# Conditioned token mixing, squared-ReLU feed-forward with gated latent path and normalisation

A Trainium2 kernel in raw Bass, and a series of changes to it. Each change is traced through the code, then its result is given.

The kernel derives per-batch mixing weights from a small conditioning MLP, mixes the tokens of `x` with them, and runs a feed-forward product with squared ReLU, a latent path and a gated routed path before normalising. It works on four blocks of four 128-row tiles: on Tensor, block 0 has its own prologue, blocks 1 and 2 run in a `Fori` loop, and the last block is written out separately. Sync issues loads and stores, Tensor runs matmuls into eight PSUM banks, Scalar makes most high parts of split operands and the activations, Vector makes low parts, the high part of the squares and most sums, and GpSimd helps with mixing and deviations. Large products use a high part and a low part of each operand, three matmuls per chunk. Order between engines comes from explicit semaphores attached to the producing instructions, and counts grow with the block number.

## The inputs

The reference program's inputs, by name, type and shape:

~~~text
x: float32 [64, 32, 512]
cond_128: float32 [64, 128]
L0_cond_W0: float32 [128, 128]
L0_cond_b0: float32 [128]
L0_cond_W1: float32 [128, 128]
L0_cond_b1: float32 [128]
L0_cond_W2: float32 [128, 8]
L0_cond_b2: float32 [8]
L0_cond_weight: float32 [8, 32, 32, 1]
L0_cond_bias_k: float32 [8, 32]
L0_ffn_gate_w: float32 [512, 8]
L0_ffn_up_w: float32 [512, 1024]
L0_ffn_down_w: float32 [1024, 512]
L0_ffn_fc1_w: float32 [512, 256]
L0_ffn_fc2_w: float32 [256, 512]
L0_ffn_expert_w: float32 [256, 256]
L0_ffn_ln_gamma: float32 [512]
L0_ffn_ln_beta: float32 [512]
~~~

## The kernel

This version passes the check below. Parts that the changes do not touch are left out, as marked.

~~~python
import concourse.bass as bass
from concourse import mybir
from contextlib import ExitStack
def adaln_ffn_kernel(
    nc: bass.Bass,
    x: bass.AP,
    mlp: bass.AP,
    kernels: bass.AP,
    latents: bass.AP,
    experts: bass.AP,
    up_w: bass.AP,
    down_w: bass.AP,
    affine: bass.AP,
    out: bass.AP,
):
    fp32 = mybir.dt.float32
    f32r = mybir.dt.float32r
    ALU = mybir.AluOpType
    ACT = mybir.ActivationFunctionType
    AX = mybir.AxisListType
    NB, C, HID = x.shape
    D = mlp.shape[0]
    K = mlp.shape[1] - NB - 2 * D - 2
    LO, K2 = slice(0, K), 2 * K
    ONE_BITS = 0x3F800000
    INT = up_w.shape[1]
    LAT = experts.shape[0]
    NE = latents.shape[1] - LAT
    P = 128
    G = P // C
    NT = NB // G
    TB = 4
    TOK = TB * P
    NBLK = NT // TB
    HC, IC, LC = HID // P, INT // P, LAT // P
    FIRST, REST = slice(0, LAT + HID // 2), slice(LAT + HID // 2, LAT + HID)
    EPS = 1e-5
    WB = 4
    UP_COLS = [(0, 1), (1, 1), (2, 2), (4, 2), (6, 2)]
    DNC = IC // 4
    UP_BANK = [m % WB for m in range(IC)]
    LAT_BANK = [0, 1]
    GATE_BANK = 2
    MIX_BANK = [3, 5, 7, 0]
# ... lines 45 to 52 left out
    aggb_dram = nc.dram_tensor("aggb_dram", (NB * C,), fp32).ap()
    ctx = ExitStack()
    with ctx:
        def sb(name, shape, dt=fp32):
            return ctx.enter_context(nc.sbuf_tensor(name, shape, dt))
        def sem(name):
            return ctx.enter_context(nc.semaphore(name))
# ... lines 60 to 134 left out
        att_bias = y_buf[0:K2, 0, 0:TOK]
        aggb_rows = sb("aggb_rows", [NB, C])
        h_sum = [h_full[:, 0, :], h_full[:, 1, :], experts_sb[:, 0, 0:TOK], experts_sb[:, 1, 0:TOK]]
        gate_rows = sb("gate_rows", [P, TB, C])
# ... lines 139 to 144 left out
        ps = ctx.enter_context(nc.psum_tensor("ps", [P, 8, TOK], fp32))
        H1 = ps[:, 4, 0:2 * NB].rearrange("p (a b) -> p a b", a=2)
        H2 = ps[:, 4, 2 * NB:4 * NB].rearrange("p (a b) -> p a b", a=2)
        LOGIT = ps[0:NB, 2, 0:K]
        ATT_T = ps[0:K2, 4, 256:256 + NB]
        ATT_P = ps[:, 1, 0:NT * K].rearrange("p (t k) -> p t k", k=K)
        WEIGHT_T = ps[:, 5, 0:K * C]
        IDLE = ps[:, 0, 0:2 * P].rearrange("p (a n) -> p a n", a=2)
        GATE = ps[:, GATE_BANK, 0:P].rearrange("p (t r) -> p t r", t=TB)
        FIRST_BIAS = ps[:, 1, :]
        AGGB_ROWS = ps[0:NB, 0, 2 * P:2 * P + C]
        Q = [ps[:, 6, :], ps[:, 7, :]]
        SPREAD = ps[:, 3, 0:P]
        LAST = slice((TB - 1) * P, TB * P)
        lat_scaled = relu_sq[:, :, 0:P]
        def shared(t):
            return ps[:, 4 + t % 2, :]
        def routed(t):
            return ps[:, 6 + t % 2, :]
        def last_shared(half):
            return [shared(TB - 1), ps[:, LAT_BANK[0], :]][half][:, 0:HID // 2]
        mlp_loaded = [sem(f"mlp_loaded{i}") for i in range(2)]
        weight_loaded = sem("weight_loaded")
        bias_loaded = sem("bias_loaded")
        experts_loaded = [sem(f"experts_loaded{i}") for i in range(LC + 1)]
        b2_loaded = sem("b2_loaded")
        x_loaded = sem("x_loaded")
        first_x_loaded = sem("first_x_loaded")
        up_loaded = [sem(f"up_loaded{i}") for i in range(len(UP_COLS))]
# ... lines 174 to 200 left out
        attP_done = sem("attP_done")
        attP_copied = sem("attP_copied")
        first_terms_ready = sem("first_terms_ready")
        first_agg_ready = sem("first_agg_ready")
        next_terms_ready = sem("next_terms_ready")
# ... lines 206 to 211 left out
        attb_lo_ready = sem("attb_lo_ready")
        rows_done = sem("rows_done")
        rows_copied = sem("rows_copied")
        rows_stored = sem("rows_stored")
        aggb_loaded = sem("aggb_loaded")
        mix0_act = sem("mix0_act")
        mix0_dve = sem("mix0_dve")
        mix0_pool = sem("mix0_pool")
        up_hi_ready = sem("up_hi_ready")
        up_lo_ready = sem("up_lo_ready")
        fc1_hi_ready = sem("fc1_hi_ready")
        fc1_lo_ready = sem("fc1_lo_ready")
# ... lines 224 to 230 left out
        bias_copied = sem("bias_copied")
        h_hi_ready = sem("h_hi_ready")
        h_lo_ready = sem("h_lo_ready")
        up_done = sem("up_done")
        relu_done = sem("relu_done")
# ... lines 236 to 251 left out
        spread_copied = sem("spread_copied")
        lat_scaled_ready = sem("lat_scaled_ready")
        last_hi_ready = sem("last_hi_ready")
        last_lo_ready = sem("last_lo_ready")
        stats_done = sem("stats_done")
        eps_added = sem("eps_added")
        mv_done = sem("mv_done")
        rstd_done = sem("rstd_done")
        gamma_done = sem("gamma_done")
        final_done = sem("final_done")
        xbeta_ready = sem("xbeta_ready")
        def wait_past(eng, semaphore, value):
            if not (isinstance(value, int) and value == 0):
                eng.wait_ge(semaphore, value)
        block = ctx.enter_context(nc.Block())
        @block.sync
        def _(sp):
            sp.dma_start(mlp_sb[:, 0:NB + D], mlp[:, 0:NB + D]).then_inc(mlp_loaded[0], 16)
            sp.dma_start(b2_rows[:, :], kernels[0, C * C + C:C * C + C + K].partition_broadcast(NB)
                         ).then_inc(b2_loaded, 16)
            for m in range(LC):
                sp.dma_start(experts_sb[:, m, FIRST], experts_v[:, m, FIRST]).then_inc(experts_loaded[m], 16)
            sp.dma_start(experts_sb[:, :, REST], experts_v[:, :, REST]).then_inc(experts_loaded[LC], 16)
            sp.dma_start(x_cur[:, 0:2, :], x_v[:, 0:2, :]).then_inc(first_x_loaded, 16)
            sp.dma_start(x_cur[:, 2:TB, :], x_v[:, 2:TB, :]).then_inc(x_loaded, 16)
            for i, (m, n) in enumerate(UP_COLS):
                cols = slice(m * P, (m + n) * P)
                sp.dma_start(up_raw[:, :, cols], up_v[:, :, cols]).then_inc(up_loaded[i], 16)
            sp.wait_ge(rows_copied, 1)
            sp.dma_start(aggb_dram.rearrange("(b o) -> b o", o=C), aggb_rows[:, :]).then_inc(rows_stored, 16)
            sp.dma_start(latents_sb[:, :, :], latents_v).then_inc(latents_loaded, 16)
            sp.dma_start(affine_sb[:, :, :], affine.partition_broadcast(P)).then_inc(affine_loaded, 16)
            sp.wait_ge(rows_stored, 16)
            sp.dma_start(agg_b[:, TOK:], aggb_dram[TOK:].partition_broadcast(P)).then_inc(aggb_loaded, 16)
            sp.wait_ge(up_hi_ready, IC)
            sp.wait_ge(up_lo_ready, IC)
            for i in range(4):
                sp.dma_start(down_raw[:, i * DNC:(i + 1) * DNC, :],
                             down_v[:, i * DNC:(i + 1) * DNC, :]).then_inc(down_loaded[i], 16)
            def load_next_x(b):
                sp.wait_ge(mix_done, HC * (b + 1))
                sp.wait_ge(xbeta_ready, b + 1)
                sp.dma_start(x_cur[:, :, :], x_v[:, bass.ds((b + 1) * TB, TB), :]).then_inc(x_loaded, 16)
            def store_block(b, tiles=TB):
                for t in range(tiles):
                    sp.wait_ge(final_done, TB * b + t + 1)
                    sp.dma_start(out_v[:, bass.ds(b * TB + t, 1), :],
                                 out_buf[:, t:t + 1, :]).then_inc(stored[t], 16)
            with sp.Fori(0, NBLK - 1) as b:
                load_next_x(b)
                store_block(b)
            store_block(NBLK - 1, TB - 1)
            for half in (0, 1):
                cols = slice(half * HID // 2, (half + 1) * HID // 2)
                sp.wait_ge(final_done, NT + half)
                sp.dma_start(out_v[:, NT - 1:NT, cols], out_buf[:, TB - 1:TB, cols]).then_inc(stored[TB - 1], 16)
            for t in range(TB - 1):
                sp.wait_ge(stored[t], 16 * NBLK)
            sp.wait_ge(stored[TB - 1], 16 * (NBLK + 1))
        @block.gpsimd
        def _(pool):
# ... lines 313 to 340 left out
            def next_mix(b):
                pool.wait_ge(mix_done, HC * (b + 1))
                pool.wait_ge(xbeta_ready, b + 1)
                pool.wait_ge(next_agg_ready, b + 1)
                for g in range(G):
                    if g > 0:
                        pool.wait_ge(mix_ready, G * b + g)
                    r = slice(g * C, (g + 1) * C)
                    nc.gpsimd.tensor_copy(mix[r, :, r], agg[r, bass.ds((b + 1) * TB, TB), :]).then_inc(mix_ready, 1)
            def x_plus_beta(b):
                pool.wait_ge(x_loaded, 16 * (b + 1))
                pool.wait_ge(final_done, TB * b)
                nc.gpsimd.tensor_tensor(x_beta, x_cur[:, :, :],
                                        beta_b.unsqueeze(1).to_broadcast([P, TB, HID]),
                                        ALU.add).then_inc(xbeta_ready, 1)
            def inverse_deviations(b):
                for t in range(TB):
                    pool.wait_ge(mv_done, 2 * (TB * b + t + 1))
                    nc.gpsimd.tensor_tensor(rstd[:, :], mv[:, 1:2], half[:, :], ALU.pow).then_inc(rstd_done, 1)
# ... lines 360 to 371 left out
        def _(act):
# ... lines 373 to 391 left out
            act.wait_ge(attT_done, 1)
            nc.scalar.copy(att_T[:, :], ATT_T).then_inc(attT_copied, 1)
            def split_up(i):
                m, n = UP_COLS[i]
                cols = slice(m * P, (m + n) * P)
                act.wait_ge(up_loaded[i], 16)
                nc.scalar.copy(up_hi[:, :, cols], up_raw[:, :, cols]).then_inc(up_hi_ready, n)
            def q_high(lc):
                act.wait_ge(q_done, lc + 1)
                nc.scalar.copy(q_hi[:, lc, :], Q[lc]).then_inc(q_hi_ready, 1)
            def mix_high(b):
                for c in range(HC):
                    act.wait_ge(h_ready, HC * (b - 1) + c + 1)
                    nc.scalar.copy(h_hi[:, c, :], h_sum[c]).then_inc(h_hi_ready, 1)
            def first_mix_high(c):
                act.wait_ge(h_kept, c + 1)
                nc.scalar.copy(h_hi[:, c, :], h_sum[c]).then_inc(h_hi_ready, 1)
            def bias_high(part):
                cols = slice(part * TOK // 2, (part + 1) * TOK // 2)
                act.wait_ge(attb_ready, part + 1)
                nc.scalar.copy(bias_parts[:, cols], att_bias[:, cols]).then_inc(attb_hi_ready[part], 1)
            def first_mix_tiles(pair):
                act.wait_ge(first_agg_ready, pair + 1)
                for g in ((0, 1, 2), (0, 1))[pair]:
                    r = slice(g * C, (g + 1) * C)
                    ts = slice(2 * pair, 2 * pair + 2)
                    nc.scalar.copy(mix[r, ts, r], agg[r, ts, :]).then_inc(mix0_act, 1)
            act.wait_ge(const_ready, 4)
            bias_high(0)
            first_mix_tiles(0)
            bias_high(1)
            first_mix_tiles(1)
            act.wait_ge(first_terms_ready, 2)
            nc.scalar.copy(att_P[:, :, :], ATT_P).then_inc(attP_copied, 1)
            split_up(0)
            act.wait_ge(bias_spread, 1)
            nc.scalar.copy(agg_b[:, 0:TOK], FIRST_BIAS).then_inc(bias_copied, 1)
            act.wait_ge(rows_done, 1)
            nc.scalar.copy(aggb_rows[:, :], AGGB_ROWS).then_inc(rows_copied, 1)
            split_up(1)
            for c in range(HC):
                first_mix_high(c)
            for i in range(2, len(UP_COLS)):
                split_up(i)
            act.wait_ge(latents_loaded, 16)
            nc.scalar.copy(fc1_hi[:, :, :], fc1_raw).then_inc(fc1_hi_ready, 1)
            def relu_square(b, m):
                act.wait_ge(up_done, IC * b + m + 1)
                wait_past(act, sq_lo_ready, IC * b + max(m - 1, 0))
                nc.scalar.activation(relu_sq[:, m % 2, :], ps[:, UP_BANK[m], :], ACT.Relu).then_inc(relu_done, 1)
                act.wait_ge(relu_done, IC * b + m + 1)
                nc.scalar.activation(relu_sq[:, m % 2, :], relu_sq[:, m % 2, :], ACT.Square).then_inc(square_done, 1)
            def latent_gate(b):
                for lc in range(LC):
                    act.wait_ge(lat_done, LC * b + lc + 1)
                    nc.scalar.copy(lat_hi[:, lc, :], ps[:, LAT_BANK[lc], :]).then_inc(lat_hi_ready, 1)
                act.wait_ge(gate_done, G * (b + 1))
                nc.scalar.copy(gate_rows[:, :, :], GATE).then_inc(gate_copied, 1)
            def scale_routed(b, tiles=TB):
                act.wait_ge(top2_done, b + 1)
                for t in range(tiles):
                    act.wait_ge(routed_done, TB * b + t + 1)
                    wait_past(act, final_done, TB * b + max(t - 1, 0))
                    nc.scalar.mul(y_buf[:, t % 2, :], routed(t), top2[:, t:t + 1]).then_inc(scaled_done, 1)
            def down_high(i):
                ks = slice(i * DNC, (i + 1) * DNC)
                act.wait_ge(down_loaded[i], 16)
                nc.scalar.copy(down_hi[:, ks, :], down_raw[:, ks, :]).then_inc(down_hi_ready, 1)
            for m in range(IC):
                relu_square(0, m)
# ... lines 462 to 481 left out
            act.wait_ge(spread_done, 1)
            nc.scalar.copy(spread_sb, SPREAD).then_inc(spread_copied, 1)
            for lc in range(LC):
                act.wait_ge(lat_scaled_ready, lc + 1)
                nc.scalar.copy(lat_hi[:, lc, LAST], lat_scaled[:, lc, :]).then_inc(last_hi_ready, 1)
            scale_routed(NBLK - 1, TB - 1)
        @block.vector
        def _(dve):
# ... lines 490 to 512 left out
            dve.wait_ge(logit_ready, 1)
            nc.vector.tensor_reduce(neg_max[:, :], logit_sb[:, :], AX.X, ALU.max, negate=True).then_inc(max_done, 1)
            dve.wait_ge(exp_done, 1)
            nc.vector.reciprocal(exp_inv[:, :], exp_sum[:, :]).then_inc(inv_done, 1)
# ... lines 517 to 527 left out
            for pair in (0, 1):
                ts = slice(2 * pair, 2 * pair + 2)
                nc.vector.tensor_tensor(
                    first_terms[:, ts, :, :], weight_T[:, :, :].unsqueeze(1).to_broadcast([P, 2, C, K]),
                    ATT_P[:, ts, :].unsqueeze(2).to_broadcast([P, 2, C, K]), ALU.mult).then_inc(first_terms_ready, 1)
                dve.wait_ge(first_terms_ready, pair + 1)
                nc.vector.tensor_reduce(agg[:, ts, :], first_terms[:, ts, :, :], AX.X, ALU.add
                                        ).then_inc(first_agg_ready, 1)
            def split_up(m, n=1):
                cols = slice(m * P, (m + n) * P)
                dve.wait_ge(up_hi_ready, m + n)
                nc.vector.tensor_tensor(up_lo[:, :, cols], up_raw[:, :, cols],
                                        up_hi[:, :, cols].bitcast(fp32), ALU.subtract).then_inc(up_lo_ready, n)
            def q_low(lc):
                dve.wait_ge(q_hi_ready, lc + 1)
                nc.vector.tensor_tensor(q_lo[:, lc, :], Q[lc], q_hi[:, lc, :].bitcast(fp32),
                                        ALU.subtract).then_inc(q_lo_ready, 1)
            def mix_bias(b, c):
                dve.wait_ge(mix_done, HC * b + c + 1)
                nc.vector.tensor_tensor(h_sum[c], ps[:, MIX_BANK[c], :],
                                        agg_b[:, bass.ds(b * TOK, TOK)], ALU.add).then_inc(h_ready, 1)
            def first_mix_bias(c):
                if c >= 2:
                    dve.wait_ge(q_done, LC)
                dve.wait_ge(mix_done, c + 1)
                nc.vector.tensor_tensor(h_sum[c], ps[:, MIX0_BANK[c], :], agg_b[:, 0:TOK], ALU.add).then_inc(h_kept, 1)
            def first_mix_low(c):
                dve.wait_ge(h_hi_ready, c + 1)
                nc.vector.tensor_tensor(h_lo[:, c, :], h_sum[c], h_hi[:, c, :].bitcast(fp32),
                                        ALU.subtract).then_inc(h_lo_ready, 1)
            def spread_aggregate(b):
                if isinstance(b, int) and b == 0:
                    dve.wait_ge(attP_copied, 1)
                    dve.wait_ge(mix0_act, 5)
                else:
                    dve.wait_ge(mix_ready, G * b)
                nc.vector.tensor_tensor(
                    next_terms, weight_T[:, :, :].unsqueeze(1).to_broadcast([P, TB, C, K]),
                    att_P[:, bass.ds((b + 1) * TB, TB), :].unsqueeze(2).to_broadcast([P, TB, C, K]),
                    ALU.mult).then_inc(next_terms_ready, 1)
            def sum_aggregate(b):
                dve.wait_ge(next_terms_ready, b + 1)
                nc.vector.tensor_reduce(agg[:, bass.ds((b + 1) * TB, TB), :], next_terms, AX.X, ALU.add).then_inc(next_agg_ready, 1)
            def mix_low(b, c):
                dve.wait_ge(h_hi_ready, HC * b + c + 1)
                nc.vector.tensor_tensor(h_lo[:, c, :], h_sum[c], h_hi[:, c, :].bitcast(fp32),
                                        ALU.subtract).then_inc(h_lo_ready, 1)
            dve.wait_ge(const_ready, 2)
            dve.wait_ge(first_agg_ready, 2)
            for g in (2, 3):
                r = slice(g * C, (g + 1) * C)
                nc.vector.tensor_copy(mix[r, 2:TB, r], agg[r, 2:TB, :]).then_inc(mix0_dve, 1)
            split_up(0)
            dve.wait_ge(bias_copied, 1)
            first_mix_bias(0)
            split_up(1)
            first_mix_bias(1)
            first_mix_low(0)
            first_mix_bias(2)
            first_mix_low(1)
            first_mix_bias(3)
            first_mix_low(2)
            first_mix_low(3)
            split_up(2, 2)
            split_up(4, 2)
            split_up(6, 2)
            def split_square(b, m):
                dve.wait_ge(square_done, IC * b + m + 1)
                nc.vector.tensor_copy(sq_hi[:, m, :], relu_sq[:, m % 2, :]).then_inc(sq_hi_ready, 1)
                dve.wait_ge(sq_hi_ready, IC * b + m + 1)
                nc.vector.tensor_tensor(sq_lo[:, m, :], relu_sq[:, m % 2, :], sq_hi[:, m, :].bitcast(fp32),
                                        ALU.subtract).then_inc(sq_lo_ready, 1)
            def latent_low(b):
                for lc in range(LC):
                    dve.wait_ge(lat_hi_ready, LC * b + lc + 1)
                    nc.vector.tensor_tensor(lat_lo[:, lc, :], ps[:, LAT_BANK[lc], :],
                                            lat_hi[:, lc, :].bitcast(fp32), ALU.subtract).then_inc(lat_lo_ready, 1)
            def top_two(b):
                dve.wait_ge(gate_copied, b + 1)
                nc.vector.transpose(logits[:, :, :].rearrange("p t e -> p (t e)"),
                                    gate_rows[:, :, :].rearrange("p t r -> p (t r)")).then_inc(gate_turned, 1)
                dve.wait_ge(latents_loaded, 16)
                dve.wait_ge(gate_turned, b + 1)
                for t in range(TB):
                    nc.vector.max(out=top8[:, t, :], in_=logits[:, t, 0:NE]).then_inc(top8_done, 1)
                dve.wait_ge(top8_done, TB * (b + 1))
                nc.vector.tensor_tensor(top2[:, :], top8[:, :, 0], top8[:, :, 1], ALU.add).then_inc(top2_done, 1)
# ... lines 615 to 664 left out
            def down_low(i):
                ks = slice(i * DNC, (i + 1) * DNC)
                dve.wait_ge(down_hi_ready, i + 1)
                nc.vector.tensor_tensor(down_lo[:, ks, :], down_raw[:, ks, :], down_hi[:, ks, :].bitcast(fp32),
                                        ALU.subtract).then_inc(down_lo_ready, 1)
            def fc1_low():
                dve.wait_ge(fc1_hi_ready, 1)
                nc.vector.tensor_tensor(fc1_lo[:, :, :], fc1_raw, fc1_hi[:, :, :].bitcast(fp32),
                                        ALU.subtract).then_inc(fc1_lo_ready, 1)
            def first_x_plus_beta():
                dve.wait_ge(affine_loaded, 16)
                dve.wait_ge(first_x_loaded, 16)
                dve.wait_ge(x_loaded, 16)
                dve.wait_ge(down_hi_ready, 2)
                dve.wait_ge(down_lo_ready, 2)
                nc.vector.tensor_tensor(x_beta, x_cur[:, :, :], beta_b.unsqueeze(1).to_broadcast([P, TB, HID]),
                                        ALU.add).then_inc(xbeta_ready, 1)
            split_square(0, 0)
# ... lines 683 to 736 left out
            for lc in range(LC):
                nc.vector.tensor_tensor(lat_scaled[:, lc, :], ps[:, LAT_BANK[lc], LAST], spread_sb,
                                        ALU.mult).then_inc(lat_scaled_ready, 1)
            for lc in range(LC):
# ... lines 741 to 745 left out
            normalise_last()
        @block.tensor
        def _(pe):
            def stay_warm(n):
                for i in range(n):
                    nc.tensor.matmul(IDLE, idle[:, :], idle[:, :].unsqueeze(1).to_broadcast([P, 2, P]),
                                     start=True, stop=True)
            def fold_expert(lc, half, m):
                cols = slice(half * HID // 2, (half + 1) * HID // 2)
                return nc.tensor.matmul(Q[lc][:, cols], expert_T[:, m, lc * P:(lc + 1) * P],
                                        fc2_raw[:, m, cols], start=(m == 0), stop=(m == LC - 1))
            pe.wait_ge(dve_const, 1)
            stay_warm(9)
            pe.wait_ge(const_ready, 1)
            pe.wait_ge(mlp_loaded[0], 16)
            nc.tensor.matmul(H1, w0_sb, cond_T.unsqueeze(1).to_broadcast([D, 2, NB]),
                             start=True, stop=True).then_inc(h1_done, 1)
            stay_warm(4)
            pe.wait_ge(dve_const, 3)
# ... lines 765 to 768 left out
            pe.wait_ge(gelu_done, 1)
            nc.tensor.matmul(H2, w1_sb, hid1[:, :].unsqueeze(1).to_broadcast([D, 2, NB]),
                             start=True, stop=True).then_inc(h2_done, 1)
            pe.wait_ge(weight_t_ready, 1)
            nc.tensor.matmul(WEIGHT_T, repeat[:, :, :].rearrange("j g i -> j (g i)"), weight_pad,
                             start=True, stop=True).then_inc(weightT_done, 1)
            pe.wait_ge(gelu_done, 2)
            nc.tensor.matmul(LOGIT, hid2[:, :], w2_sb, start=True, stop=True).then_inc(logit_done, 1)
            pe.wait_ge(experts_loaded[0], 16)
            fold_expert(0, 0, 0)
# ... lines 779 to 782 left out
            pe.wait_ge(att_tiles_ready, 1)
            nc.tensor.matmul(ATT_P.rearrange("p t k -> p (t k)"), sel[:, :, :].rearrange("b g i -> b (g i)"),
                             att_tiles[:, :, :].rearrange("b t k -> b (t k)"),
                             start=True, stop=True).then_inc(attP_done, 1)
            pe.wait_ge(att_done, 1)
            nc.tensor.transpose(ATT_T, att[:, :, :].rearrange("b a k -> b (a k)"),
                                ident[0:NB, 0:NB]).then_inc(attT_done, 1)
            pe.wait_ge(experts_loaded[LC], 16)
            fold_expert(0, 1, 0)
            fold_expert(0, 1, 1).then_inc(q_done, 1)
            fold_expert(1, 1, 0)
            fold_expert(1, 1, 1).then_inc(q_done, 1)
            pe.wait_ge(bias_loaded, 16)
            pe.wait_ge(attT_copied, 1)
            nc.tensor.matmul(AGGB_ROWS, att_T[0:K, :], bias_raw[0:K, :], start=True, stop=True).then_inc(rows_done, 1)
            def mix_chunk(b, c, bank):
                for t in range(TB):
                    last = nc.tensor.matmul(ps[:, bank, t * P:(t + 1) * P],
                                            x_cur[:, t, c * P:(c + 1) * P], mix[:, t, :], start=True, stop=True)
                last.then_inc(mix_done, 1)
            def first_mix_tiles(c, tiles):
                for t in tiles:
                    last = nc.tensor.matmul(ps[:, MIX0_BANK[c], t * P:(t + 1) * P], x_cur[:, t, c * P:(c + 1) * P],
                                            mix[:, t, :], start=True, stop=True)
                return last
            pe.wait_ge(first_x_loaded, 16)
            pe.wait_ge(mix0_pool, 1)
            pe.wait_ge(mix0_act, 3)
            for c in range(HC - 1):
                first_mix_tiles(c, (0, 1))
            pe.wait_ge(attb_lo_ready, 2)
            pe.wait_ge(attP_copied, 1)
            nc.tensor.matmul(FIRST_BIAS, ones[:, :], bias_rows, start=True, stop=True).then_inc(bias_spread, 1)
            first_mix_tiles(HC - 1, (0, 1))
            pe.wait_ge(x_loaded, 16)
            pe.wait_ge(mix0_act, 5)
            pe.wait_ge(mix0_dve, 2)
            for c in range(HC):
                first_mix_tiles(c, (2, 3)).then_inc(mix_done, 1)
            def three_products(dst, a_hi, a_lo, b_hi, b_lo, first, last):
                nc.tensor.matmul(dst, a_hi, b_hi, start=first, stop=False)
                nc.tensor.matmul(dst, a_hi, b_lo, start=False, stop=False)
                return nc.tensor.matmul(dst, a_lo, b_hi, start=False, stop=last)
            def up_chunk(m, c):
                cols = slice(m * P, (m + 1) * P)
                return three_products(ps[:, UP_BANK[m], :], up_hi[:, c, cols], up_lo[:, c, cols],
                                      h_hi[:, c, :], h_lo[:, c, :], c == 0, c == HC - 1)
            def up_first_block():
                pe.wait_ge(rows_copied, 1)
                pe.wait_ge(bias_copied, 1)
                for c in range(HC):
                    pe.wait_ge(h_hi_ready, c + 1)
                    for m in (0, 1):
                        cols = slice(m * P, (m + 1) * P)
                        pe.wait_ge(up_lo_ready, m + 1)
                        nc.tensor.matmul(ps[:, UP_BANK[m], :], up_hi[:, c, cols], h_hi[:, c, :],
                                         start=(c == 0), stop=False)
                        nc.tensor.matmul(ps[:, UP_BANK[m], :], up_lo[:, c, cols], h_hi[:, c, :],
                                         start=False, stop=False)
                    pe.wait_ge(h_lo_ready, c + 1)
                    for m in (0, 1):
                        last = nc.tensor.matmul(ps[:, UP_BANK[m], :], up_hi[:, c, m * P:(m + 1) * P], h_lo[:, c, :],
                                                start=False, stop=(c == HC - 1))
                        if c == HC - 1:
                            last.then_inc(up_done, 1)
                for m in range(2, IC):
                    pe.wait_ge(up_lo_ready, m + 1)
                    if m < WB:
                        pe.wait_ge(h_kept, m - 1)
                    else:
                        pe.wait_ge(relu_done, m - WB + 1)
                    for c in range(HC):
                        last = up_chunk(m, c)
                    last.then_inc(up_done, 1)
            def up_product(b):
                for m in range(IC):
                    if m >= WB:
                        pe.wait_ge(relu_done, IC * b + m - WB + 1)
                    for c in range(HC):
                        if m == 0:
                            pe.wait_ge(h_hi_ready, HC * b + c + 1)
                            pe.wait_ge(h_lo_ready, HC * b + c + 1)
                        last = up_chunk(m, c)
                    last.then_inc(up_done, 1)
            def latent_product(b):
                for lc in range(LC):
                    cols = slice(lc * P, (lc + 1) * P)
                    pe.wait_ge(relu_done, IC * b + WB + lc + 1)
                    for c in range(HC):
                        last = three_products(ps[:, LAT_BANK[lc], :], fc1_hi[:, c, cols], fc1_lo[:, c, cols],
                                              h_hi[:, c, :], h_lo[:, c, :], c == 0, c == HC - 1)
                    last.then_inc(lat_done, 1)
            def gate_product(b):
                pe.wait_ge(relu_done, IC * b + WB + LC + 1)
                pe.wait_ge(h_kept, HC)
                last = [None] * G
                for c in range(HC):
                    tokens = h_sum[c].rearrange("p (t q r) -> p q t r", q=G, r=C)
                    for q in range(G):
                        last[q] = nc.tensor.matmul(ps[q * C:q * C + NE, GATE_BANK, 0:P], gate_raw[:, c, :],
                                                   tokens[:, q, :, :], start=(c == 0), stop=(c == HC - 1),
                                                   tile_position=(0, q * C))
                for q in range(G):
                    last[q].then_inc(gate_done, 1)
            def down_product(b, first_block=False, last_block=False):
                for t in range(TB):
                    rows = slice(t * P, (t + 1) * P)
# ... lines 890 to 892 left out
                    if last_block and t == TB - 1:
                        pe.wait_ge(last_lo_ready, LC)
                        for half in (0, 1):
                            cols = slice(half * HID // 2, (half + 1) * HID // 2)
                            for lc in range(LC):
                                three_products(last_shared(half), lat_hi[:, lc, rows], lat_lo[:, lc, rows],
                                               q_hi[:, lc, cols], q_lo[:, lc, cols], lc == 0, False)
                            for m in range(IC):
                                last = three_products(last_shared(half), sq_hi[:, m, rows], sq_lo[:, m, rows],
                                                      down_hi[:, m, cols], down_lo[:, m, cols],
                                                      False, m == IC - 1)
                            last.then_inc(shared_done, 1)
                        continue
# ... lines 906 to 920 left out
                    if last_block and t == 0:
                        pe.wait_ge(top2_done, NBLK)
                        nc.tensor.matmul(SPREAD, top2[:, TB - 1:TB].to_broadcast([P, P]), ident[:, :],
                                         start=True, stop=True).then_inc(spread_done, 1)
            def block_of(b, first_block=False, last_block=False):
                if first_block:
                    up_first_block()
# ... lines 928 to 932 left out
                if not last_block:
                    pe.wait_ge(x_loaded, 16 * (b + 2))
                    pe.wait_ge(mix_ready, G * (b + 1))
                    pe.wait_ge(relu_done, IC * (b + 1))
                    mix_chunk(b + 1, 0, MIX_BANK[0])
                    if first_block:
                        pe.wait_ge(h_lo_ready, HC - 1)
                    else:
                        pe.wait_ge(y_done, TB * b)
# ... lines 942 to 947 left out
                down_product(b, first_block, last_block)
            block_of(0, first_block=True)
            with pe.Fori(1, NBLK - 1) as b:
                block_of(b)
            block_of(NBLK - 1, last_block=True)
_OUTS = [((64, 32, 512), 'float32')]
def kernel(x, cond_128, L0_cond_W0, L0_cond_b0, L0_cond_W1, L0_cond_b1, L0_cond_W2, L0_cond_b2, L0_cond_weight,
# ... lines 955 to 979 left out
    }
    nc = _bacc.Bacc("TRN2", target_bir_lowering=False, num_devices=1)
    arrays, args = {}, []
    for name, value in ins.items():
        v = _np.ascontiguousarray(value)
        arrays[f"in_{name}_dram"] = v
        args.append(nc.dram_tensor(f"in_{name}_dram", v.shape, _mybir.dt.from_np(v.dtype), kind="ExternalInput").ap())
    for i, (shape, dtype) in enumerate(_OUTS):
        dt = _mybir.dt.from_np(_np.dtype(dtype))
        args.append(nc.dram_tensor(f"out_{i}_dram", shape, dt, kind="ExternalOutput").ap())
# ... lines 990 to 994 left out
~~~

## The check

Each version is built for the chip and then run in the instruction-level simulator with its race detector on. The run must end, and the outputs must be finite and agree with the reference within bounds. A version can fail by a data race (a PSUM bank conflict among them), a semaphore race, a deadlock, NaN or inf, wrong values, a read of memory that it has not written, or a refusal by the build. The simulator fills memory that was never written with NaN and refuses most reads of bytes that still belong to an earlier tile.

## Change 1, to the kernel above

~~~diff
--- before.py
+++ after.py
@@ -577,12 +577,12 @@
             for g in (2, 3):
                 r = slice(g * C, (g + 1) * C)
                 nc.vector.tensor_copy(mix[r, 2:TB, r], agg[r, 2:TB, :]).then_inc(mix0_dve, 1)
-            split_up(0)
             dve.wait_ge(bias_copied, 1)
             first_mix_bias(0)
+            split_up(0)
+            first_mix_low(0)
+            first_mix_bias(1)
             split_up(1)
-            first_mix_bias(1)
-            first_mix_low(0)
             first_mix_bias(2)
             first_mix_low(1)
             first_mix_bias(3)
@@ -830,7 +830,18 @@
             def up_first_block():
                 pe.wait_ge(rows_copied, 1)
                 pe.wait_ge(bias_copied, 1)
-                for c in range(HC):
+                pe.wait_ge(h_hi_ready, 1)
+                pe.wait_ge(up_lo_ready, 1)
+                nc.tensor.matmul(ps[:, UP_BANK[0], :], up_hi[:, 0, 0:P], h_hi[:, 0, :], start=True, stop=False)
+                nc.tensor.matmul(ps[:, UP_BANK[0], :], up_lo[:, 0, 0:P], h_hi[:, 0, :], start=False, stop=False)
+                pe.wait_ge(h_lo_ready, 1)
+                nc.tensor.matmul(ps[:, UP_BANK[0], :], up_hi[:, 0, 0:P], h_lo[:, 0, :], start=False, stop=False)
+                pe.wait_ge(up_hi_ready, 2)
+                nc.tensor.matmul(ps[:, UP_BANK[1], :], up_hi[:, 0, P:2 * P], h_hi[:, 0, :], start=True, stop=False)
+                nc.tensor.matmul(ps[:, UP_BANK[1], :], up_hi[:, 0, P:2 * P], h_lo[:, 0, :], start=False, stop=False)
+                pe.wait_ge(up_lo_ready, 2)
+                nc.tensor.matmul(ps[:, UP_BANK[1], :], up_lo[:, 0, P:2 * P], h_hi[:, 0, :], start=False, stop=False)
+                for c in range(1, HC):
                     pe.wait_ge(h_hi_ready, c + 1)
                     for m in (0, 1):
                         cols = slice(m * P, (m + 1) * P)
~~~

This change has Vector run `first_mix_bias(0)` before `split_up(0)` and `first_mix_low(0)` before `split_up(1)`, and gives the first chunk of `up_first_block` its own sequence of matmuls and waits. Two things are to be checked: whether Vector's and Scalar's new meeting order in `up_hi_ready`, `h_kept` and `h_hi_ready` contains no cycle, and whether each separate matmul's operands are covered by an earlier wait.

Vector now runs `first_mix_bias(0)`, `split_up(0)`, `first_mix_low(0)`, `first_mix_bias(1)`, `split_up(1)`, which need `mix_done` 1, `up_hi_ready` 1, `h_hi_ready` 1, `mix_done` 2 and `up_hi_ready` 2. Scalar runs `split_up(0)`, the `agg_b` and `aggb_rows` copies, `split_up(1)`, then `first_mix_high(0)`. Its splits wait on `up_loaded`, and `first_mix_high(0)` needs `h_kept` 1, which Vector gives before it waits on either split. `first_mix_high(1)` needs `h_kept` 2, which Vector gives after `h_hi_ready` 1. All four `mix_done` increments precede `up_first_block` on Tensor, so the order has no cycle.

In bank 0, the first two matmuls follow `h_hi_ready` 1 and `up_lo_ready` 1. Vector raises `up_lo_ready` only after `dve.wait_ge(up_hi_ready, m + n)`, so `up_hi[:, 0, 0:P]` is covered too. The third follows `h_lo_ready` 1.

In bank 1, `up_hi_ready` 2 covers columns `P:2 * P`, and `up_lo_ready` 2 stands before the `up_lo` product. Each bank gets one `start=True`, and `c == 0` is false throughout `range(1, HC)`, so the sums are kept.

Verdict: it passes the check.

Result: the version passed the check.

## Change 2, on top of change 1

~~~diff
--- before.py
+++ after.py
@@ -423,13 +423,14 @@
             first_mix_tiles(1)
             act.wait_ge(first_terms_ready, 2)
             nc.scalar.copy(att_P[:, :, :], ATT_P).then_inc(attP_copied, 1)
-            split_up(0)
+            act.wait_ge(rows_done, 1)
+            nc.scalar.copy(aggb_rows[:, :], AGGB_ROWS).then_inc(rows_copied, 1)
             act.wait_ge(bias_spread, 1)
             nc.scalar.copy(agg_b[:, 0:TOK], FIRST_BIAS).then_inc(bias_copied, 1)
-            act.wait_ge(rows_done, 1)
-            nc.scalar.copy(aggb_rows[:, :], AGGB_ROWS).then_inc(rows_copied, 1)
+            split_up(0)
+            first_mix_high(0)
             split_up(1)
-            for c in range(HC):
+            for c in range(1, HC):
                 first_mix_high(c)
             for i in range(2, len(UP_COLS)):
                 split_up(i)
@@ -812,6 +813,7 @@
                 first_mix_tiles(c, (0, 1))
             pe.wait_ge(attb_lo_ready, 2)
             pe.wait_ge(attP_copied, 1)
+            pe.wait_ge(first_terms_ready, 2)
             nc.tensor.matmul(FIRST_BIAS, ones[:, :], bias_rows, start=True, stop=True).then_inc(bias_spread, 1)
             first_mix_tiles(HC - 1, (0, 1))
             pe.wait_ge(x_loaded, 16)
@@ -845,9 +847,8 @@
                     pe.wait_ge(h_hi_ready, c + 1)
                     for m in (0, 1):
                         cols = slice(m * P, (m + 1) * P)
-                        pe.wait_ge(up_lo_ready, m + 1)
                         nc.tensor.matmul(ps[:, UP_BANK[m], :], up_hi[:, c, cols], h_hi[:, c, :],
-                                         start=(c == 0), stop=False)
+                                         start=False, stop=False)
                         nc.tensor.matmul(ps[:, UP_BANK[m], :], up_lo[:, c, cols], h_hi[:, c, :],
                                          start=False, stop=False)
                     pe.wait_ge(h_lo_ready, c + 1)
~~~

This change moves Scalar's `aggb_rows` and `agg_b` copies and `first_mix_high(0)` earlier, adds a Tensor wait on `first_terms_ready`, and drops the `up_lo_ready` wait and the start flag from the loop in `up_first_block`. Two things are to be checked: whether every wait in Scalar's new order is met without work queued behind it, and whether earlier waits cover the loop's reads of `up_lo`.

After its copy into `att_P`, Scalar waits in turn on `rows_done` 1, `bias_spread` 1, `up_loaded[0]`, `h_kept` 1 and `up_loaded[1]`. Tensor issues the `AGGB_ROWS` matmul before `FIRST_BIAS`. Scalar's share of what these two need, which includes `attT_copied`, `attP_copied` and the first 3 of `mix0_act`, stands above the moved lines. The added Tensor wait asks for `first_terms_ready` 2, which Scalar itself passed before that copy.

`h_kept` 1 comes from `first_mix_bias(0)`, which Vector runs ahead of `split_up(0)`. It needs `bias_copied` 1, raised by Scalar two steps earlier, and `mix_done` 1, which Tensor raises before `up_first_block`. `first_mix_high(1)` needs `h_kept` 2, which Vector gives after `h_hi_ready` 1. No Scalar wait depends on work queued behind it.

Before the loop, Tensor passes `pe.wait_ge(up_lo_ready, 1)` and `pe.wait_ge(up_lo_ready, 2)`. The loop reads column groups 0 and 1, for which the dropped wait asked 1 and 2. Vector's `split_up` writes `up_lo[:, :, cols]`, every chunk at once. In `range(1, HC)`, `c == 0` is false, so `start=False` changes no flag.

Verdict: it passes the check.

Result: the version passed the check.

## Change 3, to the kernel above

~~~diff
--- before.py
+++ after.py
@@ -273,10 +273,11 @@
                 sp.dma_start(experts_sb[:, m, FIRST], experts_v[:, m, FIRST]).then_inc(experts_loaded[m], 16)
             sp.dma_start(experts_sb[:, :, REST], experts_v[:, :, REST]).then_inc(experts_loaded[LC], 16)
             sp.dma_start(x_cur[:, 0:2, :], x_v[:, 0:2, :]).then_inc(first_x_loaded, 16)
-            sp.dma_start(x_cur[:, 2:TB, :], x_v[:, 2:TB, :]).then_inc(x_loaded, 16)
             for i, (m, n) in enumerate(UP_COLS):
                 cols = slice(m * P, (m + n) * P)
                 sp.dma_start(up_raw[:, :, cols], up_v[:, :, cols]).then_inc(up_loaded[i], 16)
+                if i == 0:
+                    sp.dma_start(x_cur[:, 2:TB, :], x_v[:, 2:TB, :]).then_inc(x_loaded, 16)
             sp.wait_ge(rows_copied, 1)
             sp.dma_start(aggb_dram.rearrange("(b o) -> b o", o=C), aggb_rows[:, :]).then_inc(rows_stored, 16)
             sp.dma_start(latents_sb[:, :, :], latents_v).then_inc(latents_loaded, 16)
~~~

This change issues the load of `x_cur[:, 2:TB, :]` after the first `up_raw` load instead of before it. Two things are to be checked: whether every reader of `x_cur[:, 2:TB, :]` waits on `x_loaded` rather than on the order of issue, and whether each wait on `up_loaded[0]` and `x_loaded` still counts only the load it stands for.

In the prologue, Tensor reads tiles 2 and 3 of `x_cur` in `first_mix_tiles(c, (2, 3))`, after `pe.wait_ge(x_loaded, 16)`. Its earlier calls use tiles `(0, 1)` and follow `first_x_loaded`. Vector's `first_x_plus_beta` reads all four tiles and waits for 16 on both semaphores, and GpSimd's `x_plus_beta` waits for `16 * (b + 1)`. Every one of these readers goes by a semaphore, so the place of the load among Sync's issues orders nothing they rely on.

`up_loaded` is a list with one semaphore per entry of `UP_COLS`. The load for `i == 0` adds 16 to `up_loaded[0]`, and the moved load adds 16 to `x_loaded`. The Trainium skill's page "DMA: Bandwidth & Descriptors" states that the full 16 means all data has landed.

The next addition to `x_loaded` is in `load_next_x(0)`, behind `sp.wait_ge(mix_done, HC * (b + 1))`. Those 4 increments need `x_loaded` at 16 first, so the two loads are never in flight together and the first 16 stands for the moved load. No Sync wait separates old place from new.

Verdict: it passes the check.

Result: the version passed the check.

## Change 4, to the kernel above

~~~diff
--- before.py
+++ after.py
@@ -273,7 +273,6 @@
                 sp.dma_start(experts_sb[:, m, FIRST], experts_v[:, m, FIRST]).then_inc(experts_loaded[m], 16)
             sp.dma_start(experts_sb[:, :, REST], experts_v[:, :, REST]).then_inc(experts_loaded[LC], 16)
             sp.dma_start(x_cur[:, 0:2, :], x_v[:, 0:2, :]).then_inc(first_x_loaded, 16)
-            sp.dma_start(x_cur[:, 2:TB, :], x_v[:, 2:TB, :]).then_inc(x_loaded, 16)
             for i, (m, n) in enumerate(UP_COLS):
                 cols = slice(m * P, (m + n) * P)
                 sp.dma_start(up_raw[:, :, cols], up_v[:, :, cols]).then_inc(up_loaded[i], 16)
@@ -423,13 +422,14 @@
             first_mix_tiles(1)
             act.wait_ge(first_terms_ready, 2)
             nc.scalar.copy(att_P[:, :, :], ATT_P).then_inc(attP_copied, 1)
-            split_up(0)
+            act.wait_ge(rows_done, 1)
+            nc.scalar.copy(aggb_rows[:, :], AGGB_ROWS).then_inc(rows_copied, 1)
             act.wait_ge(bias_spread, 1)
             nc.scalar.copy(agg_b[:, 0:TOK], FIRST_BIAS).then_inc(bias_copied, 1)
-            act.wait_ge(rows_done, 1)
-            nc.scalar.copy(aggb_rows[:, :], AGGB_ROWS).then_inc(rows_copied, 1)
+            split_up(0)
+            first_mix_high(0)
             split_up(1)
-            for c in range(HC):
+            for c in range(1, HC):
                 first_mix_high(c)
             for i in range(2, len(UP_COLS)):
                 split_up(i)
~~~

This change takes out the Sync load of `x_cur[:, 2:TB, :]` in the prologue and moves Scalar's `aggb_rows` and `agg_b` copies and `first_mix_high(0)` earlier. Two things are to be checked: whether Scalar's new order forms no circular wait with Vector's `split_up(0)` and `first_mix_bias(0)`, and whether `x_cur[:, 2:TB, :]` is filled and `x_loaded` reaches 16 before the first block uses them.

Vector runs `split_up(0)`, the wait on `bias_copied`, then `first_mix_bias(0)`. Scalar now raises `rows_copied` and `bias_copied` from Tensor's `rows_done` and `bias_spread`, then runs `split_up(0)`, giving `up_hi_ready` 1, then `first_mix_high(0)`, which needs `h_kept` 1. Neither Tensor matmul waits on `up_hi_ready` or `h_kept`, so Vector reaches `first_mix_bias(0)` and Scalar's new order makes no circle of its own.

With the prologue load gone, the 16 for `x_loaded` comes from the load in `load_next_x`, issued after `sp.wait_ge(up_hi_ready, IC)` and after a wait for 4 of `mix_done`. Tensor stops at `pe.wait_ge(x_loaded, 16)` with a count of 0, ahead of the matmuls that raise `mix_done`.

Vector then holds in `first_mix_bias(0)`, since `mix_done` is 0. Scalar holds in `first_mix_high(0)`, since `h_kept` is 0. `up_hi_ready` stays at 1 while `UP_COLS` would bring 8, so Sync holds before `load_next_x`. Tensor waits for Sync, Sync for Scalar, Scalar for Vector and Vector for Tensor: the circle is closed.

Verdict: it deadlocks.

Result: the version deadlocked.

~~~text
DeadlockException: Deadlock detected!
simulate(): machine quiescent with 14 timeline(s) still parked — deadlock:
  Core 0: PE waits for SP, SP waits for ACT, ACT waits for DVE, DVE waits for PE.
  The program has branches, so an instruction said to be still to come may never run.
  Core 0: PE is stuck at I-1202 (EventSemaphore, just before kernel.py:805): x_loaded (Sem108) is 0 and must be >= 16. SP I-90 (DMACopy, kernel.py:293) would add 16, but comes 10 instructions after I-70, where SP is stuck.
  Core 0: SP is stuck at I-70 (EventSemaphore, just before 
~~~

## Change 5, on top of change 2

~~~diff
--- before.py
+++ after.py
@@ -813,7 +813,6 @@
                 first_mix_tiles(c, (0, 1))
             pe.wait_ge(attb_lo_ready, 2)
             pe.wait_ge(attP_copied, 1)
-            pe.wait_ge(first_terms_ready, 2)
             nc.tensor.matmul(FIRST_BIAS, ones[:, :], bias_rows, start=True, stop=True).then_inc(bias_spread, 1)
             first_mix_tiles(HC - 1, (0, 1))
             pe.wait_ge(x_loaded, 16)
~~~

This change removes Tensor's wait on `first_terms_ready` before the `FIRST_BIAS` matmul and keeps the wait on `attP_copied`. Two things are to be checked: whether `attP_copied` reaching 1 implies that both of Vector's `first_terms` reads of `ATT_P` have finished, and whether Scalar's copy of `ATT_P` into `att_P` is complete before bank 1 is overwritten.

Vector reads `ATT_P` in two `tensor_tensor` instructions, one for each `pair` in `(0, 1)`, and each adds 1 to `first_terms_ready`. Scalar issues `act.wait_ge(first_terms_ready, 2)` directly before `nc.scalar.copy(att_P[:, :, :], ATT_P)`, and that copy carries the increment of `attP_copied`. The Trainium skill's page "PSUM — Partial Sum Buffer" states that an update attached to an engine instruction fires when the instruction completes. So `attP_copied` at 1 means the copy has finished, the copy started only with `first_terms_ready` at 2, and 2 means both Vector reads have finished.

`ATT_P` and `FIRST_BIAS` both lie in bank 1. `pe.wait_ge(attP_copied, 1)` still stands before the `FIRST_BIAS` matmul, so Scalar's read of the bank is complete before Tensor writes there.

The later consumer, `spread_aggregate`, takes `att_P`, the SBUF copy, and not the bank. The same chain keeps Scalar and Vector off bank 1 at one time, because Scalar's read begins after Vector's second. The removed wait asked for a count that Scalar had already required.

Verdict: it passes the check.

Result: the version passed the check.

## Change 6, on top of change 1

~~~diff
--- before.py
+++ after.py
@@ -273,10 +273,11 @@
                 sp.dma_start(experts_sb[:, m, FIRST], experts_v[:, m, FIRST]).then_inc(experts_loaded[m], 16)
             sp.dma_start(experts_sb[:, :, REST], experts_v[:, :, REST]).then_inc(experts_loaded[LC], 16)
             sp.dma_start(x_cur[:, 0:2, :], x_v[:, 0:2, :]).then_inc(first_x_loaded, 16)
-            sp.dma_start(x_cur[:, 2:TB, :], x_v[:, 2:TB, :]).then_inc(x_loaded, 16)
             for i, (m, n) in enumerate(UP_COLS):
                 cols = slice(m * P, (m + n) * P)
                 sp.dma_start(up_raw[:, :, cols], up_v[:, :, cols]).then_inc(up_loaded[i], 16)
+                if i == 0:
+                    sp.dma_start(x_cur[:, 2:TB, :], x_v[:, 2:TB, :]).then_inc(x_loaded, 16)
             sp.wait_ge(rows_copied, 1)
             sp.dma_start(aggb_dram.rearrange("(b o) -> b o", o=C), aggb_rows[:, :]).then_inc(rows_stored, 16)
             sp.dma_start(latents_sb[:, :, :], latents_v).then_inc(latents_loaded, 16)
@@ -577,12 +578,12 @@
             for g in (2, 3):
                 r = slice(g * C, (g + 1) * C)
                 nc.vector.tensor_copy(mix[r, 2:TB, r], agg[r, 2:TB, :]).then_inc(mix0_dve, 1)
+            split_up(0)
             dve.wait_ge(bias_copied, 1)
             first_mix_bias(0)
-            split_up(0)
+            split_up(1)
+            first_mix_bias(1)
             first_mix_low(0)
-            first_mix_bias(1)
-            split_up(1)
             first_mix_bias(2)
             first_mix_low(1)
             first_mix_bias(3)
@@ -845,9 +846,8 @@
                     pe.wait_ge(h_hi_ready, c + 1)
                     for m in (0, 1):
                         cols = slice(m * P, (m + 1) * P)
-                        pe.wait_ge(up_lo_ready, m + 1)
                         nc.tensor.matmul(ps[:, UP_BANK[m], :], up_hi[:, c, cols], h_hi[:, c, :],
-                                         start=(c == 0), stop=False)
+                                         start=False, stop=False)
                         nc.tensor.matmul(ps[:, UP_BANK[m], :], up_lo[:, c, cols], h_hi[:, c, :],
                                          start=False, stop=False)
                     pe.wait_ge(h_lo_ready, c + 1)
~~~

This change issues the second `x_cur` load after the first `up_raw` load, puts Vector's `split_up` calls ahead of the matching `first_mix_bias` calls, and drops the `up_lo_ready` wait and start flag from the loop in `up_first_block`. Two things are to be checked: whether the separate first-chunk matmuls already order `up_lo` and start both banks, and whether Vector's order has no circular wait with Scalar.

Before the loop, Tensor passes `pe.wait_ge(up_lo_ready, 1)` and `pe.wait_ge(up_lo_ready, 2)`, which are the two counts the dropped wait asked for with m 0 and 1. Vector raises them after `split_up(0)` and `split_up(1)`, each writing its columns of `up_lo` for every chunk. Banks 0 and 1 each receive a `start=True` matmul for chunk 0. The loop begins at c = 1, where `c == 0` was already false, so `start=False` leaves its flags alone.

Vector now needs `up_hi_ready` 1, `bias_copied` 1, `mix_done` 1, `up_hi_ready` 2, `mix_done` 2, then `h_hi_ready` 1. Scalar gives both `up_hi_ready` counts and `bias_copied` before `first_mix_high(0)`. That call needs `h_kept` 1 from `first_mix_bias(0)`, and `first_mix_high(1)` needs `h_kept` 2, given before Vector waits on `h_hi_ready`. Tensor raises all four `mix_done` before `up_first_block`. No circle arises.

The moved `x_cur` load still adds 16 to `x_loaded`, with no Sync wait in front, and `first_mix_tiles(c, (2, 3))` still follows `pe.wait_ge(x_loaded, 16)`.

Verdict: it passes the check.

Result: the version passed the check.

## Change 7, on top of change 1

~~~diff
--- before.py
+++ after.py
@@ -845,9 +845,8 @@
                     pe.wait_ge(h_hi_ready, c + 1)
                     for m in (0, 1):
                         cols = slice(m * P, (m + 1) * P)
-                        pe.wait_ge(up_lo_ready, m + 1)
                         nc.tensor.matmul(ps[:, UP_BANK[m], :], up_hi[:, c, cols], h_hi[:, c, :],
-                                         start=(c == 0), stop=False)
+                                         start=False, stop=False)
                         nc.tensor.matmul(ps[:, UP_BANK[m], :], up_lo[:, c, cols], h_hi[:, c, :],
                                          start=False, stop=False)
                     pe.wait_ge(h_lo_ready, c + 1)
~~~

This change removes the `up_lo_ready` wait from the loop over later chunks in `up_first_block` and sets `start=False` on its first matmul. Two things are to be checked: whether the waits before the loop already cover both column groups of `up_lo` that it reads, and whether banks 0 and 1 have each been opened by a `start=True` matmul before the loop adds to them.

Two column groups of `up_lo` are read in the loop, `0:P` for m = 0 and `P:2 * P` for m = 1. Above the loop, Tensor passes `pe.wait_ge(up_lo_ready, 1)` before its first matmul and `pe.wait_ge(up_lo_ready, 2)` before its last separate one. Vector raises the count by 1 in `split_up(0)` and by 1 in `split_up(1)`, in that order, and each instruction writes `up_lo[:, :, cols]` over all chunks, not chunk 0 alone. A count of 2 therefore covers every `up_lo` read of the loop. Since Vector waits on `up_hi_ready` first, the matching `up_hi` columns are complete as well.

Bank 0 is opened by the separate matmul of `up_hi[:, 0, 0:P]` with `start=True`, and bank 1 by the one of `up_hi[:, 0, P:2 * P]`. Both write the full 512 columns of chunk 0. The loop runs c = 1 to 3, where `(c == 0)` was False, so the literal `start=False` sets the same flag. The reads of `h_hi` and `h_lo` keep their waits on counts `c + 1`.

Verdict: it passes the check.

Result: the version passed the check.
